# A change to a kernel

A Trainium2 kernel in raw Bass. Each change is traced through the code before it is run; then its result is given, and at the end why.

## The inputs

From the reference program:

~~~python
kernel_name = 'mk_perceiver_d1_seqx_r2_18a80c'
~~~

The reference program's inputs, by name, type and shape:

~~~text
x: float32 [4, 128, 512]
ctx_768: float32 [4, 2048, 384]
L0_xattn_Wq: float32 [512, 512]
L0_xattn_bq: float32 [512]
L0_xattn_Wk: float32 [384, 512]
L0_xattn_bk: float32 [512]
L0_xattn_Wv: float32 [384, 512]
L0_xattn_bv: float32 [512]
L0_attn_W_dq: float32 [512, 128]
L0_attn_W_uq: float32 [128, 512]
L0_attn_q_ln_g: float32 [128]
L0_attn_q_ln_b: float32 [128]
L0_attn_W_dkv: float32 [512, 128]
L0_attn_W_ukv: float32 [128, 1024]
L0_attn_kv_ln_g: float32 [128]
L0_attn_kv_ln_b: float32 [128]
L0_attn_W_o: float32 [512, 512]
L0_ffn_gate_w: float32 [16, 512]
L0_ffn_bias_e: float32 [16]
L0_ffn_up_w: float32 [16, 256, 512]
L0_ffn_down_w: float32 [16, 512, 256]
L0_ffn_shared_up: float32 [1024, 512]
L0_ffn_shared_down: float32 [512, 1024]
~~~

## The kernel

This version passes the check below. Parts that the changes do not touch are left out, as marked.

~~~python
from contextlib import ExitStack
import numpy as np
import concourse.bass as bass
from concourse import mybir
P = 128
F32 = mybir.dt.float32
F32R = mybir.dt.float32r
U8 = mybir.dt.uint8
ALU = mybir.AluOpType
ACT = mybir.ActivationFunctionType
AX = mybir.AxisListType
SHARED_BLOCKS = 4
def layer_program(nc, x, ctx_in, wq, wkT, wv, wd, wu, woT, experts, bq, bk, bv, gate, bias_e,
                  gammas_betas, out):
    NB, S, D = x.shape
    NKEY, TD = ctx_in.shape[1:]
    DC = D // P
    TC = TD // P
    CHUNK = 512
    KT = CHUNK // P
    NCH = NKEY // CHUNK
    G = NB * NCH
    HEADS = 16
    DH = D // HEADS
    ROWS = P // DH
    HT = HEADS // ROWS
    NX = experts.shape[0]
    NE = gate.shape[2]
    NSH = NX - NE
    IC = 2
    HALF = DC * IC * P
    T = NB * S
    GROUPS, PER, TOP_GROUPS, TOP_K, ROUTED_SCALE = 4, 4, 2, 4, 2.5
    EPS = 1e-5
    XSCALE = float(D) ** -0.5
    HSCALE = float(DH) ** -0.5
    RING = 7
    NW = 5
    W_Q, W_K, W_V, W_D, W_O = range(NW)
    assert S == P and HALF == IC * D and NE == GROUPS * PER and wd.shape[2] == 2 * P
    assert NB == 4 and HT == 4 and ROWS == 4 and NCH == KT == 4 and NSH == SHARED_BLOCKS
    with ExitStack() as es:
        def sb(name, shape, dt=F32):
            return es.enter_context(nc.sbuf_tensor(name, shape, dt))
        def at(name, shape, offset, dt=F32):
            return nc.alloc_sbuf_tensor_at(name, shape, dt, offset=offset)
        def f32(ap):
            return ap.bitcast(F32)
        def sem(name):
            return es.enter_context(nc.semaphore(name))
        ident = sb("ident", [P, P])
        upper = sb("upper", [P, P])
        lowest = sb("lowest", [P, 1])
        mhalf = sb("mhalf", [P, 2])
        earlier = sb("earlier", [P, NE, NE])
        bq_s = sb("bq_s", [P, DC])
        bk_s = sb("bk_s", [P, DC])
        bk2 = sb("bk2", [P, DC, 2], F32R)
        bv_s = sb("bv_s", [P, D])
        gate_s = sb("gate_s", [P, DC, NE])
        gate_h = sb("gate_h", [P, DC, NE], F32R)
        gate_l = sb("gate_l", [P, DC, NE], F32R)
        bias_s = sb("bias_s", [P, NE])
        gb_s = sb("gb_s", [P, 2, 2])
        res = sb("res", [P, NB, D])
        xn = sb("xn", [P, 2, D])
        xT_h = sb("xT_h", [P, DC, T], F32R)
        xT_l = sb("xT_l", [P, DC, T], F32R)
        raw = sb("raw", [P, 2, 2 * HALF])
        uw_at = -(-nc.sbuf_base // 32) * 32
        sb("uw_space", [P, 4 * HALF])
        UW = at("UW", [P, 4 * HALF], uw_at, F32R)
        DW = sb("DW", [P, 4 * HALF], F32R)
        wv_w = sb("wv_w", [P, 2, TC * D], F32R)
        qk_s = sb("qk_s", [P, 2, D])
        v_s = sb("v_s", [P, 2, D])
        hw = sb("hw", [P, 2, HEADS // ROWS * P])
        stats = sb("stats", [P, 3 * NB, 6])
        mv = sb("mv", [P, 3 * NB, 2])
        var = sb("var", [P, 3 * NB])
        rstd = sb("rstd", [P, 3 * NB])
        stats2 = sb("stats2", [P, NB, 2, 6])
        mv2 = sb("mv2", [P, NB, 2, 2])
        var2 = sb("var2", [P, NB, 2])
        rstd2 = sb("rstd2", [P, NB, 2])
        ccol = sb("ccol", [P, NB])
        xmax = sb("xmax", [P, G])
        xm = sb("xm", [P, NB])
        xnb = sb("xnb", [P, NB])
        xden = sb("xden", [P, G])
        xsum = sb("xsum", [P, NB])
        xrd = sb("xrd", [P, NB])
        hnb = sb("hnb", [P, NB, HEADS])
        hden = sb("hden", [P, NB, HEADS])
        hrd = sb("hrd", [P, NB, HEADS])
        wq_h, wq_l = UW[:, 0:2 * HALF], UW[:, 2 * HALF:4 * HALF]
        wk_h, wk_l = DW[:, 0:DC * TD], DW[:, DC * TD:2 * DC * TD]
        wu_s = at("wu_s", [P, 3 * D], uw_at)
        cf = at("cf", [P, 2, P], uw_at + 4 * 3 * D)
        hwT_first = at("hwT_first", [P, 2, HT * P], uw_at + 4 * 2 * HALF)
        onorm = at("onorm", [P, TD], uw_at + 4 * 3 * HALF)
        cqn = at("cqn", [P, 2 * P], uw_at + 4 * (3 * HALF + TD))
        oT_h, oT_l = DW[:, 2 * HALF:2 * HALF + TD], DW[:, 2 * HALF + TD:2 * HALF + 2 * TD]
        aT_first = DW[:, 2 * HALF + 2 * TD:3 * HALF + 2 * TD].rearrange("p (i t) -> p i t", i=2)
        masked = sb("masked", [P, HT * P], U8)
        wd_h, wd_l = DW[:, 0:HALF], DW[:, HALF:2 * HALF]
        u_w = [[UW[:, (2 * p + i) * HALF:(2 * p + i + 1) * HALF] for i in range(2)] for p in range(2)]
        d_w = [[DW[:, (2 * p + i) * HALF:(2 * p + i + 1) * HALF] for i in range(2)] for p in range(2)]
        start = -(-nc.sbuf_base // 32) * 32
        RING_B, CT_B, QK_B, S_B, WT_B = RING * KT * TD * 4, 4 * TC * CHUNK * 4, 2 * TC * T * 4, 2 * NKEY * 4, 2 * CHUNK * 4
        sb("arena", [P, (RING_B + CT_B + QK_B + S_B + WT_B) // 4])
        ring_at = start
        ct_at = ring_at + RING_B
        qk_at = ct_at + CT_B
        s_at = qk_at + QK_B
        wt_at = s_at + S_B
        ring = at("ring", [P, RING, KT, TD], ring_at)
        cT = at("cT", [P, 2, 2, TC, CHUNK], ct_at, F32R)
        qk_h = at("qk_h", [P, TC, T], qk_at, F32R)
        qk_l = at("qk_l", [P, TC, T], qk_at + TC * T * 4, F32R)
        sc = at("sc", [P, 2, NKEY], s_at)
        wT = at("wT", [P, 2, CHUNK], wt_at)
        qT_h = at("qT_h", [P, DC, T], s_at, F32R)
        qT_l = at("qT_l", [P, DC, T], s_at + DC * T * 4, F32R)
        wo_w = at("wo_w", [P, 2, DC * D], ct_at, F32R)
        hwT_last = at("hwT_last", [P, 2, HT * P], ring_at)
        aT_last = at("aT_last", [P, 2, HT * P], ring_at + 4096, F32R)
        def hwT(u):
            return (hwT_first if u < NB * ROWS // 2 else hwT_last)[:, u % 2, :]
        def aT(b, i):
            return (aT_first if b < NB // 2 else aT_last)[:, i, :]
        cwb = at("cwb", [P, NE, T], ring_at)
        act = at("act", [P, 2, IC, T], ring_at + 32768)
        gh = at("gh", [P, 2, IC, T], ct_at + 2 * DC * D * 4, F32R)
        gl = at("gl", [P, 2, IC, T], s_at + NB * D * 4, F32R)
        y = at("y", [P, NB, D], s_at)
        r_exp = at("r_exp", [P, NB, NE], qk_at)
        r_one = at("r_one", [P, NB, NE], qk_at + 256)
        r_sco = at("r_sco", [P, NB, NE], qk_at + 512)
        r_sc = at("r_sc", [P, NB, NE], qk_at + 768)
        r_pair = at("r_pair", [P, NB * GROUPS, 6], qk_at + 1024)
        r_gs = at("r_gs", [P, NB, GROUPS], qk_at + 1536)
        r_g1 = at("r_g1", [P, NB, GROUPS, GROUPS], qk_at + 1664)
        r_g2 = at("r_g2", [P, NB, GROUPS, GROUPS], qk_at + 1920)
        r_gr = at("r_gr", [P, NB, GROUPS], qk_at + 2176)
        r_gm = at("r_gm", [P, NB, GROUPS], qk_at + 2304)
        r_msk = at("r_msk", [P, NB, NE], qk_at + 2432)
        r_w = at("r_w", [P, NB, NE], qk_at + 2688)
        r_sum = at("r_sum", [P, NB], qk_at + 2944)
        cw = at("cw", [P, NB, NE], qk_at + 2976)
        cwT = at("cwT", [NE, T], qk_at + 3232)
        r_c1 = at("r_c1", [P, NB, NE, NE], s_at)
        r_c2 = at("r_c2", [P, NB, NE, NE], s_at + 4096)
        cw_dram = nc.dram_tensor("cw_dram", (NE, T), F32, kind="Internal").ap()
        bank = [es.enter_context(nc.psum_tensor(f"bank{i}", [P, 512], F32)) for i in range(8)]
        x_in, small_in = [sem(f"x_in{b}") for b in range(NB)], sem("small_in")
        raw_in = [sem("raw_in0"), sem("raw_in1")]
        ctx_at = [sem(f"ctx_in{i}") for i in range(RING)]
        consts = sem("consts")
        w_hi, w_lo, w_lo_pool = sem("w_hi"), sem("w_lo"), sem("w_lo_pool")
        LO_Q, LO_V, LO_D, LO_O = 1, 2, 3, 4
        u_hi, u_lo, d_hi, d_lo = sem("u_hi"), sem("u_lo"), sem("d_hi"), sem("d_lo")
        var_ok, rstd_ok, xn_ok, xT_mm, xhi_ok, xlo_ok = (sem(n) for n in ("var_ok", "rstd_ok", "xn_ok", "xT_mm", "xhi_ok", "xlo_ok"))
        small_ok, wu_in = sem("small_ok"), sem("wu_in")
        bv_ok = sem("bv_ok")
        q_mm, qhi_ok, qlo_ok, qk_mm, qkhi_ok, qklo_ok, c_mm, c_ok = (sem(n) for n in (
            "q_mm", "qhi_ok", "qlo_ok", "qk_mm", "qkhi_ok", "qklo_ok", "c_mm", "c_ok"))
        cT_mm, cThi_ok, cTlo_ok, s_mm, s_ok, xnb_ok, w_ok, wT_mm, wT_ok, o_mm, o_ok = (sem(n) for n in (
            "cT_mm", "cThi_ok", "cTlo_ok", "s_mm", "s_ok", "xnb_ok", "w_ok", "wT_mm", "wT_ok", "o_mm", "o_ok"))
        oT_mm, oThi_ok, oTlo_ok, att_mm, down_mm, var2_ok, rstd2_ok, cqn_ok, cqT_mm, cf_ok = (sem(n) for n in (
            "oT_mm", "oThi_ok", "oTlo_ok", "att_mm", "down_mm", "var2_ok", "rstd2_ok", "cqn_ok", "cqT_mm", "cf_ok"))
        qkv_mm, qkv_ok, hs_mm, hnb_ok, exp_ok, hrd_ok, hw_ok, hwT_mm, hwT_ok, a_mm, ahi_ok, alo_ok, wo_mm, x2_ok = (sem(n) for n in (
            "qkv_mm", "qkv_ok", "hs_mm", "hnb_ok", "exp_ok", "hrd_ok", "hw_ok", "hwT_mm", "hwT_ok", "a_mm", "ahi_ok", "alo_ok", "wo_mm", "x2_ok"))
        lg_mm, rexp_ok, cw_ok, cwT_mm, cwT_ok, cw_out = (sem(n) for n in ("lg_mm", "rexp_ok", "cw_ok", "cwT_mm", "cwT_ok", "cw_out"))
        CW_PARTS = (0, 2, 4, 8, NE)
        cwb_in = [sem(f"cwb_in{i}") for i in range(len(CW_PARTS) - 1)]
        up_mm, relu_ok, sq_ok, g_ok, acc_mm, y_mm, y_ok, y_out = (sem(n) for n in (
            "up_mm", "relu_ok", "sq_ok", "g_ok", "acc_mm", "y_mm", "y_ok", "y_out"))
        dve_link, pool_link = sem("dve_link"), sem("pool_link")
        IN_SLOT = (3, 2)
        NSMALL = 7
        PAIRS = (NX - 2 - NSH) // 2
        def tok(b):
            return slice(b * S, (b + 1) * S)
        LAG = 5
        POST = NCH - 1 + LAG + 1
        U_STEP = POST + 4
        UNITS = NB * ROWS
        WO_STEP = U_STEP + ROWS - 1 + 3
        STEPS = WO_STEP + NCH * (NB - 1) + 3
        B_S, B_W, B_O, B_POST, B_A = 2, 3, 4, 5, 7
        B_ACC, B_UP = (1, B_O, B_A, B_S), ((B_POST, 0), (6, B_W))
        def rows_bank(b):
            return 1 if b < NB // 2 else B_S
        FIRST = 2
        HT_TOK = T // 2
        UP_SPLIT, DOWN_SPLIT = (25, 26), (28, 30)
        UP_STEP = ((26, 27), (28, 28))
        DOWN_STEP = ((30, 31), (31, 32))
        def half_bank(e, h):
            return B_UP[e][0] if h else B_POST
        def half(h):
            return slice(h * HT_TOK, (h + 1) * HT_TOK)
        def t_bank(g, t):
            return (0, 1, 2 if g == 0 else 6 if g < U_STEP else 0)[t]
        def hs_bank(u):
            return 0 if u % 2 and U_STEP + u > G else 6
        def batch_at(step, first):
            b, r = divmod(step - first, NCH)
            return b if r == 0 and 0 <= b < NB else None
        def unit_at(step, lag):
            u = step - U_STEP - lag
            return u if 0 <= u < UNITS else None
        order = sorted([(POST + 1 + NCH * b, "middle", b) for b in range(NB)] +
                       [(WO_STEP + 1 + NCH * b, "last", b) for b in range(NB)])
# ... lines 216 to 218 left out
        def _(sp):
# ... lines 220 to 222 left out
            def load_chunk(g):
                b, c = divmod(g, NCH)
                if g >= RING:
                    sp.wait_ge(o_mm, g - RING + 1)
                src = ctx_in[b, c * CHUNK:(c + 1) * CHUNK, :].rearrange("(p k) t -> p k t", k=KT)
                sp.dma_start(ring[:, g % RING], src).then_inc(ctx_at[g % RING], 16)
            def load_item(n, src, cols):
                sp.dma_start(raw[:, n % 2, 0:cols], src.rearrange("p c n -> p (c n)")).then_inc(raw_in[n % 2], 16)
            sp.dma_start(bq_s[:], bq).then_inc(small_in, 16)
            sp.dma_start(bk_s[:], bk).then_inc(small_in, 16)
            sp.dma_start(bv_s[:], bv.partition_broadcast(P)).then_inc(small_in, 16)
            sp.dma_start(gate_s[:], gate).then_inc(small_in, 16)
            sp.dma_start(bias_s[:], bias_e.partition_broadcast(P)).then_inc(small_in, 16)
# ... lines 236 to 254 left out
            def load_expert(e, parity):
                sp.dma_start(raw[:, parity, :], experts[bass.ds(e, 1)].rearrange("e p n -> p (e n)")).then_inc(raw_in[parity], 16)
# ... lines 257 to 259 left out
            def load_next(e, parity):
                sp.wait_ge(u_lo, e + 1)
                sp.wait_ge(d_lo, e + 1)
                load_expert(e + 2, parity)
# ... lines 264 to 268 left out
            for i in range(len(CW_PARTS) - 1):
                part = slice(CW_PARTS[i], CW_PARTS[i + 1])
                sp.dma_start(cwb[:, part, :], cw_dram[part, :].partition_broadcast(P)).then_inc(cwb_in[i], 16)
                if i == 1:
# ... lines 273 to 281 left out
        def _(pool):
# ... lines 283 to 295 left out
            def inverse_root(n):
                pool.wait_ge(var_ok, n + 1)
                nc.gpsimd.tensor_tensor(rstd[:, n:n + 1], var[:, n:n + 1], mhalf[:, 0:1], ALU.pow).then_inc(rstd_ok, 1)
            for n in range(NB):
                inverse_root(n)
            pool.wait_ge(w_hi, W_Q + 1)
            nc.gpsimd.tensor_tensor(wq_l[:, 0:HALF], raw[:, 0, 0:HALF], f32(wq_h[:, 0:HALF]), ALU.subtract).then_inc(w_lo_pool, 1)
            pool.wait_ge(w_hi, W_K + 1)
            nc.gpsimd.tensor_tensor(wk_l, raw[:, 1, 0:DC * TD], f32(wk_h), ALU.subtract).then_inc(w_lo_pool, 1)
            pool.wait_ge(xn_ok, NB)
            pool.wait_ge(small_in, 16 * NSMALL)
            nc.gpsimd.tensor_tensor(res[:], res[:], bv_s[:].unsqueeze(1).to_broadcast([P, NB, D]), ALU.add).then_inc(bv_ok, 1)
            for step in range(1, STEPS):
                if (b := batch_at(step, POST + 1)) is not None:
                    inverse_root(norm_no["middle", b])
                if (b := batch_at(step, POST + 2)) is not None:
                    pool.wait_ge(var2_ok, b + 1)
                    nc.gpsimd.tensor_tensor(rstd2[:, b, :], var2[:, b, :], mhalf[:, 0:2], ALU.pow).then_inc(rstd2_ok, 1)
                if (u := unit_at(step, 1)) is not None:
                    b, r = divmod(u, ROWS)
                    pool.wait_ge(hrd_ok, u + 1)
                    w3 = hw[:, u % 2, :].rearrange("p (j k) -> p j k", j=HT)
                    rd = hrd[:, b, r * HT:(r + 1) * HT].unsqueeze(2).to_broadcast([P, HT, P])
                    nc.gpsimd.tensor_tensor(w3, w3, rd, ALU.mult).then_inc(hw_ok, 1)
                if (b := batch_at(step, WO_STEP)) is not None:
                    inverse_root(norm_no["last", b])
        @block.scalar
        def _(act_e):
            copy = nc.scalar.copy
            def item_hi(n, dst, cols):
                act_e.wait_ge(raw_in[n % 2], 16 * (n // 2 + 1))
                copy(dst, raw[:, n % 2, 0:cols]).then_inc(w_hi, 1)
            def up_hi(pair, p):
                act_e.wait_ge(raw_in[p], (pair + IN_SLOT[p] + 1) * 16)
                copy(u_w[p][0], raw[:, p, 0:HALF]).then_inc(u_hi, 1)
            def down_hi(e, p):
                copy(d_w[p][0], raw[:, p, HALF:2 * HALF]).then_inc(d_hi, 1)
            def rows_hi(n, b, src):
                act_e.wait_ge(xT_mm, n + 1)
                copy(xT_h[:, :, tok(b)], src[:, :].rearrange("p (c t) -> p c t", c=DC)).then_inc(xhi_ok, 1)
            def chunk_hi(g, t):
                act_e.wait_ge(cT_mm, TC * g + t + 1)
                if g >= 2 and t == 0:
                    act_e.wait_ge(s_mm, g - 1)
                copy(cT[:, g % 2, 0, t, :], bank[t_bank(g, t)][:]).then_inc(cThi_ok, 1)
            def squares(e, p):
                for m in range(IC):
                    act_e.wait_ge(up_mm, IC * e + m + 1)
                    nc.scalar.activation(act[:, p, m, :], bank[B_UP[p][m]][:], ACT.Relu).then_inc(relu_ok, 1)
                    act_e.wait_ge(relu_ok, IC * e + m + 1)
                    nc.scalar.activation(act[:, p, m, :], act[:, p, m, :], ACT.Square).then_inc(sq_ok, 1)
            def squares_half(e, h):
                k = FIRST * h + e + 1
                a = act[:, e, :, half(h)]
                act_e.wait_ge(up_mm, k)
                nc.scalar.activation(a, bank[half_bank(e, h)][:].rearrange("p (m t) -> p m t", m=IC), ACT.Relu).then_inc(relu_ok, 1)
                act_e.wait_ge(relu_ok, k)
                nc.scalar.activation(a, a, ACT.Square).then_inc(sq_ok, 1)
            item_hi(W_Q, wq_h, 2 * HALF)
            for b in range(NB):
                rows_hi(b, b, bank[4 + b])
            item_hi(W_K, wk_h, DC * TD)
            for t in range(TC):
                chunk_hi(0, t)
            act_e.wait_ge(small_in, 16 * NSMALL)
            for j in range(DC):
                act_e.wait_ge(q_mm, j + 1)
                nc.scalar.activation(qT_h[:, j, :], bank[4 + j][:], ACT.Identity, bias=bq_s[:, j:j + 1]).then_inc(qhi_ok, 1)
            for t in range(TC):
                act_e.wait_ge(qk_mm, t + 1)
                copy(qk_h[:, t, :], bank[4 + t][:]).then_inc(qkhi_ok, 1)
            def chunk_weights(b, c):
                act_e.wait_ge(xnb_ok, b + 1)
                w = sc[:, b % 2, c * CHUNK:(c + 1) * CHUNK]
                nc.scalar.activation(w, w, ACT.Exp, bias=xnb[:, b:b + 1], scale=XSCALE,
                                     accum_out=xden[:, NCH * b + c:NCH * b + c + 1]).then_inc(w_ok, 1)
            for step in range(1, STEPS):
                if (b := batch_at(step, WO_STEP)) is not None:
                    act_e.wait_ge(a_mm, ROWS * (b + 1))
                    copy(aT(b, 0), bank[B_A][:]).then_inc(ahi_ok, 1)
                if step < G:
                    chunk_hi(step, 0)
                    chunk_hi(step, 1)
                    if step < U_STEP:
                        chunk_hi(step, 2)
                g = step - LAG
                if 0 <= g < G:
                    act_e.wait_ge(wT_mm, g + 1)
                    if g >= 2:
                        act_e.wait_ge(o_mm, g - 1)
                    copy(wT[:, g % 2, :], bank[B_W][:]).then_inc(wT_ok, 1)
                if (b := batch_at(step, POST)) is not None:
                    act_e.wait_ge(oT_mm, b + 1)
                    copy(oT_h, bank[B_POST][:, 0:TD]).then_inc(oThi_ok, 1)
                if U_STEP <= step < G:
                    chunk_hi(step, 2)
                for c in range(1, NCH):
                    if (b := batch_at(step, NCH + c)) is not None:
                        chunk_weights(b, c)
                if step == 1:
                    item_hi(W_V, wv_w[:, 0, :], TC * D)
                if step == 2:
                    item_hi(W_D, wd_h, HALF)
                if (u := unit_at(step, 2)) is not None:
                    act_e.wait_ge(hwT_mm, u + 1)
                    if u >= 2:
                        act_e.wait_ge(a_mm, u - 1)
                    copy(hwT(u), bank[B_W][:]).then_inc(hwT_ok, 1)
                if (b := batch_at(step, POST + 3)) is not None:
                    for i in (1, 0):
                        act_e.wait_ge(qkv_mm, 3 * b + 2 - i)
                        nc.scalar.activation(qk_s[:, i, :], bank[(B_S, B_POST)[i]][:], ACT.Identity,
                                             scale=(HSCALE, 1.0)[i]).then_inc(qkv_ok, 1)
                if (b := batch_at(step, WO_STEP + 1)) is not None:
                    rows_hi(norm_no["last", b], b, bank[rows_bank(b)])
                if step == G + 1:
                    act_e.wait_ge(s_mm, G)
                    item_hi(W_O, wo_w[:, 0, :], DC * D)
                for e in range(FIRST):
                    if step == UP_STEP[e][1] + 1:
                        squares_half(e, 0)
                    if step == UP_SPLIT[e]:
                        up_hi(0, e)
                    if step == DOWN_SPLIT[e]:
                        down_hi(e, e)
                if (u := unit_at(step, 0)) is not None:
                    b, r = divmod(u, ROWS)
                    act_e.wait_ge(hnb_ok, u + 1)
                    if u >= 2:
                        act_e.wait_ge(hwT_mm, u - 1)
                    for j in range(HT):
                        i = r * HT + j
                        e = nc.scalar.activation(hw[:, u % 2, j * P:(j + 1) * P], bank[hs_bank(u)][:, j * P:(j + 1) * P],
                                                 ACT.Exp, bias=hnb[:, b, i:i + 1],
                                                 accum_out=hden[:, b, i:i + 1])
                    e.then_inc(exp_ok, 1)
                if (b := batch_at(step, POST + 1)) is not None:
                    rows_hi(norm_no["middle", b], b, bank[B_POST])
                if (b := batch_at(step, POST + 2)) is not None:
                    act_e.wait_ge(cqT_mm, b + 1)
                    act_e.wait_ge(qkv_mm, 3 * b)
                    for i in range(2):
                        last = nc.scalar.activation(cf[:, i, :], bank[B_POST][:, i * P:(i + 1) * P], ACT.Identity,
                                                    bias=gb_s[:, i, 1:2], scale=gb_s[:, i, 0:1])
                    last.then_inc(cf_ok, 1)
                if (b := batch_at(step, POST + 3)) is not None:
                    act_e.wait_ge(qkv_mm, 3 * b + 3)
                    copy(v_s[:, b % 2, :], bank[B_S][:]).then_inc(qkv_ok, 1)
                if (b := batch_at(step, NCH)) is not None:
                    chunk_weights(b, 0)
                if (b := batch_at(step, WO_STEP + 2)) is not None:
                    act_e.wait_ge(lg_mm, b + 1)
                    nc.scalar.activation(r_exp[:, b, :], bank[rows_bank(b)][:, 0:NE], ACT.Exp, scale=-1.0).then_inc(rexp_ok, 1)
            for e in range(NSH):
                if e < FIRST:
                    squares_half(e, 1)
                else:
                    squares(e, e % 2)
                up_hi(e // 2 + 1, e % 2)
# ... lines 455 to 469 left out
        def _(dve):
            V_ = nc.vector
            links = [0]
            def link(ins):
                links[0] += 1
                ins.then_inc(dve_link, 1)
                dve.wait_ge(dve_link, links[0])
            def item_lo(n, hi, lo, cols):
                dve.wait_ge(w_hi, n + 1)
                V_.tensor_tensor(lo, raw[:, n % 2, 0:cols], f32(hi), ALU.subtract).then_inc(w_lo, 1)
            def up_lo(e, p):
                dve.wait_ge(u_hi, e + 1)
                V_.tensor_tensor(u_w[p][1], raw[:, p, 0:HALF], f32(u_w[p][0]), ALU.subtract).then_inc(u_lo, 1)
            def down_lo(e, p):
                dve.wait_ge(d_hi, e + 1)
                V_.tensor_tensor(d_w[p][1], raw[:, p, HALF:2 * HALF], f32(d_w[p][0]), ALU.subtract).then_inc(d_lo, 1)
            def moments(n, b):
                link(V_.bn_stats(stats[:, n, :], res[:, b, :]))
                link(V_.bn_aggr(mv[:, n, :], stats[:, n, :]))
                V_.tensor_scalar(var[:, n:n + 1], mv[:, n, 1:2], EPS, None, ALU.add).then_inc(var_ok, 1)
            def normalise(n, b):
                if n >= 2:
                    dve.wait_ge(xT_mm, n - 1)
                dve.wait_ge(rstd_ok, n + 1)
                V_.tensor_scalar(xn[:, n % 2, :], res[:, b, :], mv[:, n, 0:1], rstd[:, n:n + 1],
                                 ALU.subtract, ALU.mult).then_inc(xn_ok, 1)
            def rows_lo(n, b, src):
                dve.wait_ge(xhi_ok, n + 1)
                V_.tensor_tensor(xT_l[:, :, tok(b)], src[:, :].rearrange("p (c t) -> p c t", c=DC),
                                 f32(xT_h[:, :, tok(b)]), ALU.subtract).then_inc(xlo_ok, 1)
            def mask_and_max(u, between=lambda: None):
                b, r = divmod(u, ROWS)
                s3 = bank[hs_bank(u)][:].rearrange("p (j k) -> p j k", j=HT)
                dve.wait_ge(hs_mm, u + 1)
                link(V_.scalar_tensor_tensor(out=masked[:].rearrange("p (j k) -> p j k", j=HT), in0=s3, scalar=0.0,
                                             in1=upper[:].unsqueeze(1).to_broadcast([P, HT, P]), op0=ALU.is_equal, op1=ALU.max))
                link(V_.copy_predicated(bank[hs_bank(u)][:], masked[:], lowest[:, 0:1].to_broadcast([P, HT * P])))
                between()
                V_.tensor_reduce(out=hnb[:, b, r * HT:(r + 1) * HT], in_=s3, op=ALU.max, axis=AX.X,
                                 negate=True).then_inc(hnb_ok, 1)
            def inverse_sums(u):
                b, r = divmod(u, ROWS)
                dve.wait_ge(exp_ok, u + 1)
                V_.reciprocal(hrd[:, b, r * HT:(r + 1) * HT], hden[:, b, r * HT:(r + 1) * HT]).then_inc(hrd_ok, 1)
            weighted, ghi_ok = sem("weighted"), sem("ghi_ok")
            def gated(e, p, routed):
                for m in range(IC):
                    k = IC * e + m + 1
                    dve.wait_ge(sq_ok, k)
                    a = act[:, p, m, :]
                    if routed:
                        V_.tensor_tensor(a, a, cwb[:, bass.ds(e - NSH, 1), :].rearrange("p e t -> p (e t)"), ALU.mult).then_inc(weighted, 1)
                        dve.wait_ge(weighted, k - IC * NSH)
                    V_.tensor_copy(gh[:, p, m, :], a).then_inc(ghi_ok, 1)
                    dve.wait_ge(ghi_ok, k)
                    V_.tensor_tensor(gl[:, p, m, :], a, f32(gh[:, p, m, :]), ALU.subtract).then_inc(g_ok, 1)
            def gated_half(e, h):
                k = FIRST * h + e + 1
                a = act[:, e, :, half(h)]
                dve.wait_ge(sq_ok, k)
                V_.tensor_copy(gh[:, e, :, half(h)], a).then_inc(ghi_ok, 1)
                dve.wait_ge(ghi_ok, k)
                V_.tensor_tensor(gl[:, e, :, half(h)], a, f32(gh[:, e, :, half(h)]), ALU.subtract).then_inc(g_ok, 1)
            def flat(t):
                return t[:].rearrange("p b e -> p (b e)")
            def ranks(dst, c1, c2, v, n):
                mine = v[:].unsqueeze(3).to_broadcast([P, NB, n, n])
                other = v[:].unsqueeze(2).to_broadcast([P, NB, n, n])
                V_.tensor_tensor(c1[:], other, mine, ALU.is_gt)
                link(V_.tensor_tensor(c2[:], other, mine, ALU.is_equal))
                link(V_.tensor_tensor(c2[:], c2[:], earlier[:, 0:n, 0:n].unsqueeze(1).to_broadcast([P, NB, n, n]), ALU.mult))
                link(V_.tensor_tensor(c1[:], c1[:], c2[:], ALU.add))
                link(V_.tensor_reduce(out=dst[:], in_=c1[:], op=ALU.add, axis=AX.X))
# ... lines 543 to 569 left out
            dve.wait_ge(w_hi, W_Q + 1)
            V_.tensor_tensor(wq_l[:, HALF:2 * HALF], raw[:, 0, HALF:2 * HALF], f32(wq_h[:, HALF:2 * HALF]),
                             ALU.subtract).then_inc(w_lo, 1)
            for b in range(NB):
                rows_lo(b, b, bank[4 + b])
            def chunk_lo(g, t):
                dve.wait_ge(cThi_ok, TC * g + t + 1)
                V_.tensor_tensor(cT[:, g % 2, 1, t, :], bank[t_bank(g, t)][:], f32(cT[:, g % 2, 0, t, :]),
                                 ALU.subtract).then_inc(cTlo_ok, 1)
# ... lines 579 to 596 left out
            for step in range(1, STEPS):
                if (b := batch_at(step, WO_STEP)) is not None:
                    dve.wait_ge(ahi_ok, b + 1)
                    V_.tensor_tensor(aT(b, 1), bank[B_A][:], f32(aT(b, 0)), ALU.subtract).then_inc(alo_ok, 1)
                if step < G:
                    chunk_lo(step, 0)
# ... lines 603 to 612 left out
                if (b := batch_at(step, POST)) is not None:
                    dve.wait_ge(oThi_ok, b + 1)
                    V_.tensor_tensor(oT_l, bank[B_POST][:, 0:TD], f32(oT_h), ALU.subtract).then_inc(oTlo_ok, 1)
                if (u := unit_at(step, 1)) is not None and step <= G + 1:
                    inverse_sums(u)
                b = batch_at(step, POST + 1)
                within = b is not None and G < step and unit_at(step, 0) is not None
                if (u := unit_at(step, 0)) is not None:
                    if within:
                        mask_and_max(u, lambda: normalise(norm_no["middle", b], b))
                    else:
                        mask_and_max(u)
                if (u := unit_at(step, 1)) is not None and step > G + 1 and u < UNITS - 1:
                    inverse_sums(u)
                if (b := batch_at(step, POST + 1)) is not None and not within:
                    normalise(norm_no["middle", b], b)
                g = step - 1
                if 0 <= g < G:
                    b, c = divmod(g, NCH)
                    dve.wait_ge(s_mm, g + 1)
                    if b >= 2:
# ... lines 634 to 644 left out
                if step == 2:
                    item_lo(W_D, wd_h, wd_l, HALF)
                if (b := batch_at(step, WO_STEP + 1)) is not None:
                    rows_lo(norm_no["last", b], b, bank[rows_bank(b)])
# ... lines 649 to 677 left out
                if step == G + 1:
                    item_lo(W_O, wo_w[:, 0, :], wo_w[:, 1, :], DC * D)
                if unit_at(step, 0) == UNITS - 1:
                    inverse_sums(UNITS - 1)
                for e in range(FIRST):
# ... lines 683 to 701 left out
            def routed_pair(i):
                for p in range(2):
                    e = i * 2 + NSH + p
                    dve.wait_ge(acc_mm, e - 1)
                    gated(e, p, True)
                    up_lo(e + 2, p)
                    down_lo(e + 1, 1 - p)
# ... lines 709 to 714 left out
            dve.wait_ge(acc_mm, NX - 3)
            gated(NX - 2, 0, True)
            down_lo(NX - 1, 1)
            dve.wait_ge(acc_mm, NX - 2)
            gated(NX - 1, 1, True)
            for b in range(NB):
                dve.wait_ge(y_mm, b + 1)
                V_.tensor_tensor(y[:, b, :], bank[B_ACC[b]][:], res[:, b, :], ALU.add).then_inc(y_ok, 1)
        @block.tensor
        def _(pe):
            mm = nc.tensor.matmul
            def split_mm(dst, a, b, start, stop):
                mm(dst, a[0], b[1], start=start, stop=False)
                mm(dst, a[0], b[0], start=False, stop=False)
                return mm(dst, a[1], b[0], start=False, stop=stop)
            def rows_T(n, dst):
                pe.wait_ge(xn_ok, n + 1)
                for c in range(DC):
                    last = nc.tensor.transpose(dst[:, c * P:(c + 1) * P], xn[:, n % 2, c * P:(c + 1) * P], ident[:])
                last.then_inc(xT_mm, 1)
# ... lines 735 to 737 left out
            def chunk_T(g, t):
                if t == 0:
                    pe.wait_ge(ctx_at[g % RING], 16 * (g // RING + 1))
                before = [TC * g_ + t_ for g_ in range(g + 1) for t_ in range(TC)
                          if TC * g_ + t_ < TC * g + t and t_bank(g_, t_) == t_bank(g, t)]
                if before:
                    pe.wait_ge(cTlo_ok, before[-1] + 1)
                elif t_bank(g, t) == 6:
                    pe.wait_ge(qklo_ok, TC)
                for k in range(KT):
                    last = nc.tensor.transpose(bank[t_bank(g, t)][:, k * P:(k + 1) * P], ring[:, g % RING, k, t * P:(t + 1) * P], ident[:])
                last.then_inc(cT_mm, 1)
# ... lines 750 to 770 left out
            for b in range(NB):
                for c in range(DC):
                    mm(bank[3][:, 2 * b:2 * b + 2], qT_h[:, c, tok(b)], bk2[:, c, :], start=c == 0, stop=False)
                    last = mm(bank[3][:, 2 * b:2 * b + 2], qT_l[:, c, tok(b)], bk2[:, c, :], start=False, stop=c == DC - 1)
            last.then_inc(c_mm, 1)
            def up(e, p, read=True):
                pe.wait_ge(u_lo, e + 1)
                for m in range(IC):
                    if read:
                        pe.wait_ge(relu_ok, IC * (e - 2) + m + 1)
                    for c in range(DC):
                        o = c * IC * P + m * P
                        last = split_mm(bank[B_UP[p][m]][:], (u_w[p][0][:, o:o + P], u_w[p][1][:, o:o + P]),
                                        (xT_h[:, c, :], xT_l[:, c, :]), c == 0, c == DC - 1)
                    last.then_inc(up_mm, 1)
            def down_tile(e, p, b, first=False, final=False):
                for m in range(IC):
                    o = m * D
                    last = split_mm(bank[B_ACC[b]][:], (gh[:, p, m, tok(b)], gl[:, p, m, tok(b)]),
                                    (d_w[p][0][:, o:o + D], d_w[p][1][:, o:o + D]), first and m == 0, final and m == IC - 1)
                return last
            def down(e, p, final=False):
                pe.wait_ge(d_lo, e + 1)
                pe.wait_ge(g_ok, IC * (e + 1))
                for b in range(NB):
                    last = down_tile(e, p, b, final=final)
                    if final:
                        last.then_inc(y_mm, 1)
                if not final:
                    last.then_inc(acc_mm, 1)
            def up_half(e, h, m):
                pe.wait_ge(u_lo, e + 1)
                for c in range(DC):
                    o = c * IC * P + m * P
                    last = split_mm(bank[half_bank(e, h)][:, m * HT_TOK:(m + 1) * HT_TOK],
                                    (u_w[e][0][:, o:o + P], u_w[e][1][:, o:o + P]),
                                    (xT_h[:, c, half(h)], xT_l[:, c, half(h)]), c == 0, c == DC - 1)
                if m == IC - 1:
                    last.then_inc(up_mm, 1)
            def first_experts(step):
                for e in range(FIRST):
                    for m in range(IC):
                        if step == UP_STEP[e][m]:
                            pe.wait_ge(xlo_ok, norm_no["last", 1] + 1)
                            if e == 0:
                                pe.wait_ge(qkv_ok, 3 * NB - 1)
                            else:
                                pe.wait_ge(relu_ok, e)
                            up_half(e, 0, m)
                    for b in range(2):
                        if step == DOWN_STEP[e][b]:
                            pe.wait_ge(d_lo, e + 1)
                            pe.wait_ge(g_ok, e + 1)
                            if e == 0:
                                pe.wait_ge(rexp_ok, 2)
                            down_tile(e, e, b, first=e == 0)
            def early(u):
                return u % ROWS != 0 and u >= ROWS + 2
            def unit_scores(u):
                b, r = divmod(u, ROWS)
                rows = slice(r * DH, (r + 1) * DH)
                pe.wait_ge(qkv_ok, 3 * b + 2)
                before = [v for v in range(u) if hs_bank(v) == hs_bank(u)]
                if before:
                    pe.wait_ge(exp_ok, before[-1] + 1)
                elif u > 0:
                    pe.wait_ge(cTlo_ok, TC * G)
                for j in range(HT):
                    o = slice(j * P, (j + 1) * P)
                    last = mm(bank[hs_bank(u)][:, o], qk_s[rows, 0, o], qk_s[rows, 1, o], start=True, stop=True)
                last.then_inc(hs_mm, 1)
            def unit_T(u, step):
                pe.wait_ge(hw_ok, u + 1)
                if step - LAG < G:
                    pe.wait_ge(wT_ok, step - LAG + 1)
                elif u >= 1:
                    pe.wait_ge(hwT_ok, u)
                for j in range(HT):
                    last = nc.tensor.transpose(bank[B_W][:, j * P:(j + 1) * P], hw[:, u % 2, j * P:(j + 1) * P], ident[:])
                last.then_inc(hwT_mm, 1)
            for step in range(1, STEPS):
                g = step
                if g < G:
                    chunk_T(g, 0)
                    chunk_T(g, 1)
                    if step < U_STEP:
                        chunk_T(g, 2)
                if (u := unit_at(step, 0)) is not None and not early(u):
                    unit_scores(u)
                g = step - LAG
                if 0 <= g < G:
                    b, c = divmod(g, NCH)
                    pe.wait_ge(w_ok, g + 1)
                    if (u := unit_at(step, 3)) is not None:
                        pe.wait_ge(hwT_ok, u + 1)
                    elif g >= 1:
# ... lines 867 to 879 left out
                if 0 <= g < G:
                    b = g // NCH
                    pe.wait_ge(cTlo_ok, TC * (g + 1))
                    if g == 0:
                        pe.wait_ge(c_ok, 1)
                        pe.wait_ge(qklo_ok, TC)
                    else:
                        pe.wait_ge(s_ok, g)
                    if (v := batch_at(step, POST + 4)) is not None:
# ... lines 889 to 893 left out
                if U_STEP <= step < G:
                    chunk_T(step, 2)
                if (u := unit_at(step, 2)) is not None and not G < step < G + LAG:
                    unit_T(u, step)
                if (b := batch_at(step, POST + 2)) is not None:
# ... lines 899 to 901 left out
                        o = c * 2 * P
                        last = split_mm(bank[B_POST][:, 0:2 * P], (xT_h[:, c, tok(b)], xT_l[:, c, tok(b)]),
                                        (wd_h[:, o:o + 2 * P], wd_l[:, o:o + 2 * P]), c == 0, c == DC - 1)
                    last.then_inc(down_mm, 1)
                if (b := batch_at(step, POST + 3)) is not None:
                    pe.wait_ge(cf_ok, b + 1)
                    pe.wait_ge(wu_in, 16)
                    for i in (1, 0):
                        if i == 0 and step <= G:
                            pe.wait_ge(s_ok, step)
                        elif i == 0:
                            pe.wait_ge(x2_ok, b - 1)
                        for j in range(HT):
                            last = mm(bank[(B_S, B_POST)[i]][:, j * P:(j + 1) * P], wu_s[:, i * D + j * P:i * D + (j + 1) * P],
                                      cf[:, i, :], start=True, stop=True)
                        last.then_inc(qkv_mm, 1)
                if (b := batch_at(step, WO_STEP + 1)) is not None:
                    if b == 1:
                        pe.wait_ge(rexp_ok, b)
                    elif b >= 2:
                        pe.wait_ge(x2_ok, b + 1)
                    rows_T(norm_no["last", b], bank[rows_bank(b)])
                if (b := batch_at(step, WO_STEP)) is not None:
                    pe.wait_ge(w_lo, LO_O)
                    pe.wait_ge(alo_ok, b + 1)
                    if b < NB - 1:
                        pe.wait_ge(qkv_ok, 3 * (b + 2))
                    else:
                        pe.wait_ge(rexp_ok, b)
                    for j in range(HT):
                        last = split_mm(bank[B_S][:], (aT(b, 0)[:, j * P:(j + 1) * P], aT(b, 1)[:, j * P:(j + 1) * P]),
                                        (wo_w[:, 0, j * D:(j + 1) * D], wo_w[:, 1, j * D:(j + 1) * D]), j == 0, j == HT - 1)
                    last.then_inc(wo_mm, 1)
                if (u := unit_at(step, -1)) is not None and early(u):
                    unit_scores(u)
                if (u := unit_at(step, 2)) is not None and G < step < G + LAG:
                    unit_T(u, step)
                g = step - LAG
                if 0 <= g < G:
                    b, c = divmod(g, NCH)
                    pe.wait_ge(wT_ok, g + 1)
                    if c == 0 and b >= 1:
                        pe.wait_ge(o_ok, b)
                    for k in range(KT):
                        last = mm(bank[B_O][:, 0:TD], wT[:, g % 2, k * P:(k + 1) * P], ring[:, g % RING, k, :],
                                  start=(c == 0 and k == 0), stop=(c == NCH - 1 and k == KT - 1))
                    last.then_inc(o_mm, 1)
                if step <= U_STEP + UNITS + 1:
                    first_experts(step)
                if (u := unit_at(step, 2)) is not None:
                    b, r = divmod(u, ROWS)
                    rows = slice(r * DH, (r + 1) * DH)
                    pe.wait_ge(hwT_ok, u + 1)
                    pe.wait_ge(qkv_ok, 3 * b + 3)
                    if r == 0 and b >= 1:
                        pe.wait_ge(alo_ok, b)
                    for j in range(HT):
                        h = j * ROWS + r
                        last = mm(bank[B_A][rows, j * P:(j + 1) * P], v_s[:, b % 2, h * DH:(h + 1) * DH],
                                  hwT(u)[:, j * P:(j + 1) * P], start=True, stop=True)
                    last.then_inc(a_mm, 1)
                if (b := batch_at(step, POST)) is not None:
                    pe.wait_ge(w_lo, LO_V)
                    pe.wait_ge(oTlo_ok, b + 1)
                    for t in range(TC):
                        last = split_mm(bank[B_POST][:], (oT_h[:, t * P:(t + 1) * P], oT_l[:, t * P:(t + 1) * P]),
                                        (wv_w[:, 0, t * D:(t + 1) * D], wv_w[:, 1, t * D:(t + 1) * D]), t == 0, t == TC - 1)
                    last.then_inc(att_mm, 1)
                if (b := batch_at(step, POST + 1)) is not None:
                    rows_T(norm_no["middle", b], bank[B_POST])
                if (b := batch_at(step, POST + 2)) is not None:
                    pe.wait_ge(cqn_ok, b + 1)
                    for i in range(2):
                        last = nc.tensor.transpose(bank[B_POST][:, i * P:(i + 1) * P], cqn[:, i * P:(i + 1) * P], ident[:])
                    last.then_inc(cqT_mm, 1)
                if (b := batch_at(step, POST + 3)) is not None:
                    pe.wait_ge(qkv_ok, 3 * b + 2)
                    mm(bank[B_S][:], cf[:, 1, :], wu_s[:, 2 * D:3 * D], start=True, stop=True).then_inc(qkv_mm, 1)
                if (b := batch_at(step, WO_STEP + 2)) is not None:
                    pe.wait_ge(xlo_ok, norm_no["last", b] + 1)
                    for c in range(DC):
                        last = split_mm(bank[rows_bank(b)][:, 0:NE], (xT_h[:, c, tok(b)], xT_l[:, c, tok(b)]),
                                        (gate_h[:, c, :], gate_l[:, c, :]), c == 0, c == DC - 1)
                    last.then_inc(lg_mm, 1)
                if step > U_STEP + UNITS + 1:
                    first_experts(step)
            for e in range(FIRST):
                pe.wait_ge(relu_ok, FIRST)
                for m in range(IC):
                    up_half(e, 1, m)
            pe.wait_ge(rexp_ok, NB)
            def down_half(e):
                pe.wait_ge(g_ok, FIRST + e + 1)
                for b in (2, 3):
                    last = down_tile(e, e, b, first=e == 0)
                last.then_inc(acc_mm, 1)
            down_half(0)
            pe.wait_ge(relu_ok, FIRST + 1)
            up(2, 0, read=False)
            down_half(1)
            pe.wait_ge(relu_ok, FIRST + 2)
            up(3, 1, read=False)
            pe.wait_ge(cw_ok, 1)
            pe.wait_ge(relu_ok, IC * 2 + 1)
            for b in range(NB):
                last = nc.tensor.transpose(bank[B_UP[0][0]][0:NE, tok(b)], cw[:, b, :], ident[:])
            last.then_inc(cwT_mm, 1)
            down(2, 0)
            pe.wait_ge(cwT_ok, 1)
# ... lines 1011 to 1018 left out
            down(NX - 2, 0)
            down(NX - 1, 1, final=True)
def kernel(**inputs):
    import concourse.bacc as bacc
    from concourse.bass_utils import run_bass_kernel_spmd
    a = {k: np.asarray(v) for k, v in inputs.items()}
    D = a["x"].shape[2]
    def rows(w):
        return w.reshape(-1, P, w.shape[1]).transpose(1, 0, 2)
    up_w, down_w = a["L0_ffn_up_w"], a["L0_ffn_down_w"]
    inner = up_w.shape[1]
# ... lines 1030 to 1037 left out
    arrays = {
        "x": a["x"],
        "ctx": a["ctx_768"],
        "wq": rows(a["L0_xattn_Wq"]),
        "wkT": rows(a["L0_xattn_Wk"].T),
        "wv": rows(a["L0_xattn_Wv"]),
        "wd": rows(np.concatenate([a["L0_attn_W_dq"], a["L0_attn_W_dkv"]], axis=1)),
        "wu": rows(np.concatenate([a["L0_attn_W_uq"], a["L0_attn_W_ukv"]], axis=1)),
        "woT": rows(a["L0_attn_W_o"].T),
        "experts": np.concatenate([ups, downs], axis=2),
        "bq": a["L0_xattn_bq"].reshape(-1, P).T,
        "bk": a["L0_xattn_bk"].reshape(-1, P).T,
        "bv": a["L0_xattn_bv"],
        "gate": rows(a["L0_ffn_gate_w"].T),
        "bias_e": a["L0_ffn_bias_e"],
        "gammas_betas": gb.reshape(P, 2, 2),
# ... lines 1054 to 1056 left out
    aps = [nc.dram_tensor(f"in_{k}", v.shape, mybir.dt.from_np(v.dtype), kind="ExternalInput").ap() for k, v in arrays.items()]
    out = nc.dram_tensor("out_y", a["x"].shape, F32, kind="ExternalOutput").ap()
    layer_program(nc, *aps, out)
    r = run_bass_kernel_spmd(nc, [{f"in_{k}": v for k, v in arrays.items()}], core_ids=[0])
    return r.results[0]["out_y"]
~~~

## The check

Each version is built for the chip and then run in the instruction-level simulator with its race detector on. The run must end, and the outputs must be finite and agree with the reference within bounds. A version can fail by a data race, a semaphore race, a deadlock, NaN or inf, wrong values, a read of memory that it has not written, or a refusal by the build. The simulator fills memory that was never written with NaN and refuses most reads of bytes that still belong to an earlier tile.

## Change 1, to the kernel above

~~~diff
--- before.py
+++ after.py
@@ -56,7 +56,6 @@
         bq_s = sb("bq_s", [P, DC])
         bk_s = sb("bk_s", [P, DC])
         bk2 = sb("bk2", [P, DC, 2], F32R)
-        bv_s = sb("bv_s", [P, D])
         gate_s = sb("gate_s", [P, DC, NE])
         gate_h = sb("gate_h", [P, DC, NE], F32R)
         gate_l = sb("gate_l", [P, DC, NE], F32R)
@@ -125,8 +124,13 @@
         wo_w = at("wo_w", [P, 2, DC * D], ct_at, F32R)
         hwT_last = at("hwT_last", [P, 2, HT * P], ring_at)
         aT_last = at("aT_last", [P, 2, HT * P], ring_at + 4096, F32R)
+        odd_at = -(-nc.sbuf_base // 32) * 32
+        sb("odd_space", [P, 2 * HT * P])
+        bv_s = at("bv_s", [P, D], odd_at)
+        hwT_odd = at("hwT_odd", [P, 2, HT * P], odd_at)
         def hwT(u):
-            return (hwT_first if u < NB * ROWS // 2 else hwT_last)[:, u % 2, :]
+            even = hwT_first if u < NB * ROWS // 2 else hwT_last
+            return (even, hwT_odd)[u % 2][:, u % ROWS // 2, :]
         def aT(b, i):
             return (aT_first if b < NB // 2 else aT_last)[:, i, :]
         cwb = at("cwb", [P, NE, T], ring_at)
@@ -371,7 +375,7 @@
                                      accum_out=xden[:, NCH * b + c:NCH * b + c + 1]).then_inc(w_ok, 1)
             for step in range(1, STEPS):
                 if (b := batch_at(step, WO_STEP)) is not None:
-                    act_e.wait_ge(a_mm, ROWS * (b + 1))
+                    act_e.wait_ge(a_mm, b + 1)
                     copy(aT(b, 0), bank[B_A][:]).then_inc(ahi_ok, 1)
                 if step < G:
                     chunk_hi(step, 0)
@@ -398,8 +402,8 @@
                     item_hi(W_D, wd_h, HALF)
                 if (u := unit_at(step, 2)) is not None:
                     act_e.wait_ge(hwT_mm, u + 1)
-                    if u >= 2:
-                        act_e.wait_ge(a_mm, u - 1)
+                    if u >= ROWS:
+                        act_e.wait_ge(a_mm, u // ROWS)
                     copy(hwT(u), bank[B_W][:]).then_inc(hwT_ok, 1)
                 if (b := batch_at(step, POST + 3)) is not None:
                     for i in (1, 0):
@@ -948,17 +952,17 @@
                     last.then_inc(o_mm, 1)
                 if step <= U_STEP + UNITS + 1:
                     first_experts(step)
-                if (u := unit_at(step, 2)) is not None:
-                    b, r = divmod(u, ROWS)
-                    rows = slice(r * DH, (r + 1) * DH)
+                if (u := unit_at(step, 2)) is not None and u % ROWS == ROWS - 1:
+                    b = u // ROWS
                     pe.wait_ge(hwT_ok, u + 1)
                     pe.wait_ge(qkv_ok, 3 * b + 3)
-                    if r == 0 and b >= 1:
+                    if b >= 1:
                         pe.wait_ge(alo_ok, b)
                     for j in range(HT):
-                        h = j * ROWS + r
-                        last = mm(bank[B_A][rows, j * P:(j + 1) * P], v_s[:, b % 2, h * DH:(h + 1) * DH],
-                                  hwT(u)[:, j * P:(j + 1) * P], start=True, stop=True)
+                        for r in range(ROWS):
+                            h = j * ROWS + r
+                            last = mm(bank[B_A][r * DH:(r + 1) * DH, j * P:(j + 1) * P], v_s[:, b % 2, h * DH:(h + 1) * DH],
+                                      hwT(b * ROWS + r)[:, j * P:(j + 1) * P], start=True, stop=True)
                     last.then_inc(a_mm, 1)
                 if (b := batch_at(step, POST)) is not None:
                     pe.wait_ge(w_lo, LO_V)
~~~

### Trace

**Step 1. Hunks in order.**
- `bv_s` loses its own `sb` space.
- `odd_space` is added after the arena, 4096 bytes per partition. `bv_s` (2048 bytes) and `hwT_odd` (4096 bytes) both start at `odd_at`.
- `hwT(u)` picks a buffer by `u % 2` and a slot by `u % ROWS // 2`.
- ACT at `WO_STEP` waits `a_mm >= b + 1` instead of `ROWS * (b + 1)`.
- ACT's `hwT` copy waits `a_mm >= u // ROWS`, for `u >= ROWS` only.
- PE multiplies into bank 7 (`B_A`) once per batch, 16 matmuls and one `a_mm` increment.

**Step 2. Constants.** DH = 32, so D = 512, DC = 4, HALF = 1024, T = 512. The three-entry `t_bank` and `chunk_T(g, 0..2)` give TC = 3, TD = 384. NKEY = 2048, G = 16. POST = 9, U_STEP = 13, UNITS = 16, WO_STEP = 19.

**Step 3. Does it fit?** In bytes per partition, old code:
- ident to bk2: 512+512+4+8+1024+16+16+32 = 2124. `bv_s` 2048, the gates 768, bias and gb 80: 5020.
- res 8192, xn 4096, xT 16384, raw 16384, UW 16384, DW 16384, wv_w 12288, qk_s, v_s and hw 12288: 107420.
- stats to rstd2: 288+96+48+48+192+64+32+32 = 800. ccol to xrd: 208. hnb, hden, hrd: 768. masked: 512. Sum 109708.
- Arena: 43008+24576+12288+16384+4096 = 100352. Total 210060.

The change adds 4096 and removes 2048: 212108. Rounding every small tensor to 32 bytes adds about 212, giving 212320. The Trainium skill's SBUF page leaves about 208 KiB after the descriptor scratch. About 500 bytes remain. Small builder constants are not visible, but the sum fits.

**Step 4. Is each slot unique within a batch?** For u = 0, 1, 2, 3, `u % ROWS // 2` is 0, 0, 1, 1, giving even[0], odd[0], even[1], odd[1]. Units 8 to 11 give last[0], odd[0], last[1], odd[1]. Precedence is `(u % ROWS) // 2`, so no index exceeds 1. PE reads `hwT(b * ROWS + r)` by the same function. The four buffers are distinct and the names agree.

**Step 5. Can a copy overwrite a buffer still read?** Copies for u = 0..3 have no earlier reader of this kind. u = 4 is copied at step 19 and waits `a_mm >= 1`, raised by batch 0's last matmul at step 18. u = 8 (step 23) waits 2, raised at step 22. u = 15 (step 30) waits 3, raised at step 26. The TensorE page has matmuls completing in program order, so the last increment covers all 16.

**Step 6. Can `hwT_odd` hit `bv_s` before its read?** Its first write is u = 1, at ACT step 16, after `hwT_mm >= 2`. PE reached that after `hw_ok >= 2`, and Pool raises `hw_ok` after `res + bv_s` in its own queue. Each Q7 core serves its share of one instruction before the next, and completion needs all eight, so `hw_ok` covers the `bv_s` read. The DMA write was before it through `small_in >= 16 * NSMALL`. No later reader of `bv_s` appears in the printed lines.

**Step 7. Do the even buffers change lifetime against their overlays?** `hwT_first` lies on UW[2*HALF:3*HALF], which `up_hi(0, 1)` overwrites at step 26. Batch 1's read is now at step 22, the step at which unit 7 was read before. ACT at step 23 waits `a_mm >= 2` for `aT(1, 0)`, before step 26. `hwT_last` occupies the first 4096 bytes of ring slot 0, whose last chunk g = 14 is consumed at PE step 19. u = 8 waits `hwT_mm >= 9` from step 23, later on PE. `cwb` arrives after routing, which needs batch 3's logits and therefore its attention. These hold.

**Step 8. Is `v_s` held long enough?** Batch b is read at step 18+4b. Slot b % 2 is rewritten for b+2 at step 20+4b, after `qkv_mm >= 3(b+2)+3`, whose matmul follows that read on PE. Batch b+1, at step 16+4b, uses the other slot.

**Step 9. Bank 7.** PE waits `alo_ok >= b` before writing batch b. For b = 1 at step 22, DVE's subtract was issued at its step 19, after ACT's copy through `ahi_ok`. ACT waits `a_mm >= b+1` at step 19+4b, so it reads a completed bank. The PSUM page says `first_mm` clears bits only, per bank and quadrant; every matmul is start and stop, so nothing accumulates and the j, r interleaving is harmless. Outputs begin at partitions 0, 32, 64, 96, and different column tiles may share a bank. Operand dtypes and shapes stay as before.

**Step 10. Could it hang?** Batch 0: PE step 18 waits `hwT_ok >= 4`. ACT copies u = 3 at its step 18, needing `hwT_mm >= 4` from PE's `unit_T(3)`, which precedes the attention block in the same step. ACT reaches the `a_mm >= 1` waits only at step 19. Batch 2: PE step 26, then ACT step 27. Last: `a_mm` reaches 4 at PE step 30, and ACT waits 4 at step 31. Within step 19 the wait at `WO_STEP` and that of u = 4 both ask for 1. No cycle. Whether a left-out line waits on `a_mm` cannot be seen; both printed waits were rescaled.

**Step 11. What did the dropped PE waits cover?** Units r = 0..2 no longer wait `hwT_ok >= u+1` there. Bank 4's next writer is the wT transpose, which waits `hwT_ok` by `unit_at(step, 3)`, or `unit_T`, which waits `hwT_ok >= u`. When `unit_T` waits `wT_ok` instead (step < 21), PE has already passed the transpose's wait at that step or, if first, ACT's later wT copy follows the older hwT copy in a strict FIFO. The moved `qkv_ok >= 3b+3` could have guarded bank 2. After V of batch 1 (step 16), the next printed writer is `wo` at step 19, which waits `qkv_ok >= 6`; later ones wait 9 and 12. The scores at step 13 come before the old wait at step 15, so it never covered them.

**Step 12. What did ACT's dropped `a_mm` waits cover?** `aT(1, 0)` at step 23 overwrites what `wo` of batch 0 read at PE step 19; `a_mm >= 2` comes from step 22, later. `down_hi(1, 1)` at step 30 overwrites `aT_first`, read at PE step 23; ACT waited `a_mm >= 3` at step 27, raised at step 26. `hw` is guarded by `hwT_mm`. All remain ordered.

**Step 13. Weighing.** No fault was found. The riskiest new access is ACT's first `hwT_odd` write over `bv_s`, closed by `pe.wait_ge(hw_ok, u + 1)` behind Pool's addition. Next come the thin SBUF margin and possible unseen `a_mm` waits. The forecast is that the version passes.

Verdict before the run: it passes the check (chance of passing: 88 in 100).

### Result

The version passed the check. It also gave the right result on a Trainium2 chip.

## Why change 1 passed

A near version failed with a data race:

~~~text
RaceCondition: Single-core race (core 0)
READ(hwT_even_52) without proper synchronization with prior op WRITE(UW_49) which is Activation instruction #196, but this READ is only synchronized with Activation instructions through #195.
Prior Instruction I-689 : ACT TensorCopy wait:S[raw_in1]>=48 out=[dt.float32r@UW_49_set+2048:[[4096, 128], [1, 1024]]] in=[dt.float32@raw_set+2048:[[4096, 128], [1, 1024]]]  update:S[u_hi]++1
[cut]
~~~

From that version to this one:

~~~diff
--- before.py
+++ after.py
@@ -97,5 +97,5 @@
         wu_s = at("wu_s", [P, 3 * D], uw_at)
         cf = at("cf", [P, 2, P], uw_at + 4 * 3 * D)
-        hwT_even = at("hwT_even", [P, 2, HT * P], uw_at + 4 * 2 * HALF)
+        hwT_first = at("hwT_first", [P, 2, HT * P], uw_at + 4 * 2 * HALF)
         onorm = at("onorm", [P, TD], uw_at + 4 * 3 * HALF)
         cqn = at("cqn", [P, 2 * P], uw_at + 4 * (3 * HALF + TD))
@@ -123,4 +123,5 @@
         qT_l = at("qT_l", [P, DC, T], s_at + DC * T * 4, F32R)
         wo_w = at("wo_w", [P, 2, DC * D], ct_at, F32R)
+        hwT_last = at("hwT_last", [P, 2, HT * P], ring_at)
         aT_last = at("aT_last", [P, 2, HT * P], ring_at + 4096, F32R)
         odd_at = -(-nc.sbuf_base // 32) * 32
@@ -129,5 +130,6 @@
         hwT_odd = at("hwT_odd", [P, 2, HT * P], odd_at)
         def hwT(u):
-            return (hwT_even, hwT_odd)[u % 2][:, u % ROWS // 2, :]
+            even = hwT_first if u < NB * ROWS // 2 else hwT_last
+            return (even, hwT_odd)[u % 2][:, u % ROWS // 2, :]
         def aT(b, i):
             return (aT_first if b < NB // 2 else aT_last)[:, i, :]
~~~

The place most exposed is the even `hwT` buffer. Attention for a batch is now one burst, so its four copies must live until the last unit's step: 18, 22, 26, 30. `hwT_first` occupies `UW[:, 2 * HALF:3 * HALF]`, exactly what `up_hi(0, 1)` overwrites at step 26.

The near version kept all batches there. Its message names that write: `raw_in1` >= 48, output `UW` at element 2048, 1024 long, ACT #196. The read of `hwT_even` is ordered only through #195. In ACT's step 26 the printed code puts unit 11's copy directly before `up_hi(0, 1)`, so the pair is likely batch 2's burst, which waits `hwT_ok` >= 12 and nothing about the next ACT write. Nothing made ACT wait for that burst.

Here `even = hwT_first if u < NB * ROWS // 2 else hwT_last` moves batches 2 and 3 to the ring. `hwT_first` is last read at step 22, and ACT at step 23 waits `a_mm` >= 2 before reaching step 26. Ring slot 0 had its last chunk, 14, read at PE step 19, before `unit_T(8)` at step 23 releases the first copy into `hwT_last`.

The deciding rule comes from the code and message: overlaid bytes that one engine reads and another engine overwrites need a wait covering the last read before a new write.

The trace in hindsight. Step 7 decided it: last `hwT_first` read at step 22, `a_mm` >= 2 at step 23, overwrite at step 26. The near message confirms that overlay.

Step 11 is false in "later ones wait 9 and 12". That fits only `wo` for batches 1 and 2. `wo` of batch 3 waits `rexp_ok` >= 3; the `i == 0` matmuls into bank 2 at steps 20 and 24 wait `x2_ok` >= 1 and 2; the V matmuls there wait `qkv_ok` >= 8 and 11. The conclusion is unharmed. Step 11 also names the wrong bank in "Bank 4's next writer is the wT transpose": both transposes write `B_W`, which is bank 3, and bank 4 is `B_O`. The waits it lists are those of bank 3, so its argument stands with the number corrected.

The byte total in step 3 recounts to 212108. The pass settles its doubt about space and step 10's about left-out `a_mm` waits, as far as the build and simulator go; the chip result was right as well.

To carry over. When a change delays reads into one burst per batch, list every name laid over those bytes and find, for each later write, the wait that covers the burst's last read.
